# A change to a kernel

A Trainium2 kernel in Tile. Each change is traced through the code before it is run; then its result is given, and at the end why.

## The inputs

The reference program's inputs, by name, type and shape:

~~~text
L0_attn_hidden_states: float32 [4, 256, 256]
L0_attn_w_qkv: float32 [768, 256]
L0_attn_q_norm_w: float32 [256]
L0_attn_k_norm_w: float32 [256]
L0_attn_w_o: float32 [256, 256]
L0_ffn_w_up_q: int32 [1024, 256]
L0_ffn_w_up_scale: float32 [1024, 4]
L0_ffn_b_up: float32 [1024]
L0_ffn_w_up_lora_a: float32 [256, 16]
L0_ffn_w_up_lora_b: float32 [16, 1024]
L0_ffn_w_down_q: int32 [256, 1024]
L0_ffn_w_down_scale: float32 [256, 16]
L0_ffn_b_down: float32 [256]
L0_ffn_w_down_lora_a: float32 [1024, 16]
L0_ffn_w_down_lora_b: float32 [16, 256]
L1_attn_W_xproj: float32 [160, 256]
L1_attn_b_xproj: float32 [160]
L1_attn_W_dt: float32 [256, 128]
L1_attn_b_dt: float32 [256]
L1_attn_A_log: float32 [256, 16]
L1_ffn_ln1_w: float32 [256]
L1_ffn_ln2_w: float32 [256]
L1_ffn_Wq: float32 [256, 4096]
L1_ffn_Wk: float32 [256, 512]
L1_ffn_Wv: float32 [256, 512]
L1_ffn_Wo: float32 [4096, 256]
L1_ffn_Wr: float32 [256, 32]
L1_ffn_expert_bias: float32 [32]
L1_ffn_Wg: float32 [32, 256, 128]
L1_ffn_Wu: float32 [32, 256, 128]
L1_ffn_Wd: float32 [32, 128, 256]
L1_ffn_Wsg: float32 [256, 128]
L1_ffn_Wsu: float32 [256, 128]
L1_ffn_Wsd: float32 [128, 256]
~~~

## The kernel

This version passes the check below. Parts that the changes do not touch are left out, as marked.

~~~python
import math
from contextlib import ExitStack
import concourse.bass as bass
from concourse import mybir
from concourse.masks import make_identity
from concourse._compat import with_exitstack
F32 = mybir.dt.float32
I32 = mybir.dt.int32
BF16 = mybir.dt.bfloat16
AF = mybir.ActivationFunctionType
ALU = mybir.AluOpType
AX = mybir.AxisListType
SYNC = mybir.DependencyInfo(mybir.DependencyClass.Sync, mybir.DependencyReason.DATA)
P = 128
B = 4
S = 256
D = 256
ORDER = mybir.DependencyInfo(mybir.DependencyClass.NoSync, mybir.DependencyReason.SCHED_ONLY)
NT = B * S // P
BIG = 1e30
NH0 = 16
HD0 = 16
FF = 1024
DR = 128
NS = 16
NH = 32
KVH = 4
HD = 128
NE = 32
TOPK = 8
CAP = B * S
FEWEST = B * S * TOPK // P
TILES = FEWEST + NE - 1
EARLY = ((B - 1) * S * TOPK - NE * (P - 1)) // P
ROW = D + NE + 1
SUMS = 4
PAIRS = NH // 2
OPEN_AT = 26
@with_exitstack
def block_kernel(ctx: ExitStack, tc, out, a):
    nc = tc.nc
    V, A, G, T = nc.vector, nc.scalar, nc.gpsimd, nc.tensor
    const = ctx.enter_context(tc.tile_pool(name="const", bufs=1, side="left"))
    stat = ctx.enter_context(tc.tile_pool(name="stat", bufs=4, side="left"))
    l1w = ctx.enter_context(tc.tile_pool(name="l1w", bufs=1, side="left"))
    gen = ctx.enter_context(tc.tile_pool(name="gen", bufs=8, side="left"))
    dram = ctx.enter_context(tc.tile_pool(name="dram", bufs=1, space=bass.MemoryType.DRAM))
    psum = ctx.enter_context(tc.tile_pool(name="psum", bufs=2, space=bass.MemoryType.PSUM))
    def ps(name, tag="w"):
        return psum.tile([P, 512], F32, tag=tag, name=name, bufs=6 if tag == "w" else 2)
    def g2(name, dtype=F32):
        return gen.tile([P, 512], dtype, tag="g2", name=name)
    def halves(t):
        return t.rearrange("p (t d) -> p t d", t=2)
    def load(pool, src, shape, name, dtype=F32, bufs=None):
        t = pool.tile(shape, dtype, tag=name, name=name, bufs=bufs)
        nc.sync.dma_start(out=t, in_=src)
        return t
    A.preload_act_table_set("natural_log_exp_and_others")
    x = const.tile([P, NT, D], F32, tag="x", name="x")
    x_dram = a["x"].rearrange("(t p) d -> p t d", p=P)
    def load_x(b):
        nc.sync.dma_start(out=x[:, 2 * b : 2 * b + 2, :], in_=x_dram[:, 2 * b : 2 * b + 2, :])
    load_x(0)
    early = ExitStack()
    l0w = early.enter_context(tc.tile_pool(name="l0w", bufs=1, side="right"))
    wqkv = load(l0w, a["wqkvT"].rearrange("(c p) n -> p c n", p=P), [P, 2, 3 * D], "wqkv")
    rc0 = load(l0w, a["rope0c"].rearrange("p (t k d) -> p t k d", t=2, k=2), [P, 2, 2, HD0], "rc0")
    rs0 = load(l0w, a["rope0s"].rearrange("p (t k d) -> p t k d", t=2, k=2), [P, 2, 2, HD0], "rs0")
    qkw = load(l0w, a["qkw"].partition_broadcast(P), [P, 2 * D], "qkw")
    wo0 = l0w.tile([P, NH0 // 4, D], F32, tag="wo0", name="wo0")
    ident = const.tile([P, P], F32, tag="ident", name="ident")
    make_identity(nc, ident)
    masks = const.tile([P, 4 * P], F32, tag="masks", name="masks")
    G.memset(masks, 0.0)
    for c in (1, 3):
        G.affine_select(
            out=masks[:, c * P : (c + 1) * P], in_=masks[:, c * P : (c + 1) * P],
            pattern=[[-1, P]], compare_op=ALU.is_ge, fill=BIG, base=0, channel_multiplier=1,
        )
    G.affine_select(
        out=masks[:, 2 * P : 3 * P], in_=masks[:, 2 * P : 3 * P],
        pattern=[[1, P]], compare_op=ALU.is_gt, fill=BIG, base=0, channel_multiplier=-1,
    )
    mask_first = masks[:, P : 2 * P]
    mask_window = masks[:, 2 * P : 4 * P]
    mask_causal = masks[:, 0 : 2 * P]
    ones16 = const.tile([P, P], BF16, tag="ones16", name="ones16")
    before16 = const.tile([P, P], BF16, tag="before16", name="before16")
    G.memset(ones16, 1.0)
    G.memset(before16, 1.0)
    G.affine_select(
        out=before16, in_=before16, pattern=[[1, P]], compare_op=ALU.is_gt, fill=0.0,
        base=0, channel_multiplier=-1,
    )
    part = const.tile([P, 1], F32, tag="part", name="part")
    parti = const.tile([P, 1], I32, tag="parti", name="parti")
    G.iota(parti, pattern=[[0, 1]], base=0, channel_multiplier=1)
    G.tensor_copy(part, parti)
    enum = const.tile([P, NE], F32, tag="enum", name="enum")
    enumi = const.tile([P, NE], I32, tag="enumi", name="enumi")
    G.iota(enumi, pattern=[[1, NE]], base=0, channel_multiplier=0)
    G.tensor_copy(enum, enumi)
    base1 = const.tile([P, NE], F32, tag="base1", name="base1")
    V.tensor_scalar(base1, enum, float(CAP), 1.0, ALU.mult, ALU.add)
    ones_ne = const.tile([P, NE], F32, tag="ones_ne", name="ones_ne")
    V.memset(ones_ne, 1.0)
    chosen = const.tile([P, NE], F32, tag="chosen", name="chosen")
    V.memset(chosen, 0.0)
    slots = dram.tile([NE * CAP, ROW], F32, tag="slots", name="slots")
    sums = [dram.tile([CAP + P, D], F32, tag=f"sum{j}", name=f"sum{j}") for j in range(SUMS)]
    def rsqrt(ve, n, name):
        y = stat.tile([P, n], F32, tag=f"rsq_y{n}", name=f"{name}_y")
        t = stat.tile([P, n], F32, tag=f"rsq_t{n}", name=f"{name}_t")
        r = stat.tile([P, n], F32, tag=f"rsq_r{n}", name=f"{name}_r")
        A.activation(t, ve, AF.Ln)
        A.activation(y, t, AF.Exp, scale=-0.5)
        V.tensor_tensor(t, y, y, ALU.mult)
        V.tensor_tensor(t, t, ve, ALU.mult)
        V.tensor_scalar(t, t, -0.5, 1.5, ALU.mult, ALU.add)
        V.tensor_tensor(r, y, t, ALU.mult)
        return r
    def layer_norm(dst, src, name):
        st = stat.tile([P, 2, 6], F32, tag="ln_st", name=f"{name}_st")
        mv = stat.tile([P, 2, 2], F32, tag="ln_mv", name=f"{name}_mv")
        ve = stat.tile([P, 2], F32, tag="ln_ve", name=f"{name}_ve")
        for t in range(2):
# ... lines 128 to 135 left out
    def rms_scale(src, eps, name):
        ss = stat.tile([P, 2], F32, tag="rms_ss", name=f"{name}_ss")
        ve = stat.tile([P, 2], F32, tag="rms_ve", name=f"{name}_ve")
        junk = g2(f"{name}_junk")
        for t in range(2):
            A.activation(junk[:, 0:D], src[:, t, :], AF.Square, accum_out=ss[:, t : t + 1])
        V.tensor_scalar(ve, ss, 1.0 / D, eps, ALU.mult, ALU.add)
        return rsqrt(ve, 2, name)
    def transposed(src, name):
        pt = halves(ps(name))
        for t in range(2):
            for c in range(2):
                T.transpose(
                    pt[:, c, t * P : (t + 1) * P], src[:, t, c * P : (c + 1) * P], ident
                )
        return pt
    def rows(b):
        return x[:, 2 * b : 2 * b + 2, :]
    w_up = l0w.tile([P, 2, FF], F32, tag="w_up", name="w_up")
    w_dn = l0w.tile([P, FF // P, D], F32, tag="w_dn", name="w_dn")
    def dequantise(deq):
# ... lines 157 to 163 left out
        for c in range(2):
            for h in range(2):
                cols = slice(h * 512, (h + 1) * 512)
                q = deq.tile([P, 512], I32, tag=f"upq{c}_{h}", name=f"upq{c}_{h}")
                s = deq.tile([P, 512], F32, tag=f"ups{c}_{h}", name=f"ups{c}_{h}")
                nc.sync.dma_start(out=q, in_=a["upq"][c * P : (c + 1) * P, cols])
                for j in range(2):
                    nc.sync.dma_start(
                        out=s[j * 64 : (j + 1) * 64, :],
                        in_=a["ups"][2 * c + j, cols].partition_broadcast(64),
                    )
                parts.append((q, s))
        for k in range(4):
            q = halves(deq.tile([P, 512], I32, tag=f"dnq{k}", name=f"dnq{k}"))
            s = halves(deq.tile([P, 512], F32, tag=f"dns{k}", name=f"dns{k}"))
# ... lines 179 to 186 left out
        for c in range(2):
            for h in range(2):
                cols = slice(h * 512, (h + 1) * 512)
                q, s = parts[2 * c + h]
                V.scalar_tensor_tensor(s, q, -7.5, s, ALU.add, ALU.mult)
                pl = ps(f"lora_up{c}_{h}")
                T.matmul(pl, up_a[:, c * P : (c + 1) * P], up_b[:, cols], start=True, stop=True)
                V.tensor_tensor(w_up[:, c, cols], s, pl, ALU.add)
                yield
        for k in range(4):
# ... lines 197 to 199 left out
            for i in range(2):
                r = 2 * k + i
                T.matmul(pl[:, i, :], dn_a[:, r * P : (r + 1) * P], dn_b, start=True, stop=True)
            V.tensor_tensor(w_dn[:, 2 * k : 2 * k + 2, :], s, pl, ALU.add)
            yield
    l0 = early.enter_context(tc.tile_pool(name="l0", bufs=1, side="right"))
    sets = []
    def l0_set(pool):
        i = len(sets)
        qpads = [pool.tile([P, NH0, 32], F32, tag=f"qpad{t}", name=f"qpad{i}_{t}") for t in range(2)]
        kpads = [pool.tile([P, NH0, 32], F32, tag=f"kpad{t}", name=f"kpad{i}_{t}") for t in range(2)]
        v = pool.tile([P, 2, NH0, 32], F32, tag="v", name=f"l0_v{i}")
        for pad in kpads:
            G.memset(pad, -1.0)
        for pad in qpads:
            G.memset(pad, 0.0)
        G.memset(v, 0.0)
        G.memset(v[:, :, :, HD0 : HD0 + 1], 1.0)
        sets.append({"pool": pool, "qpads": qpads, "kpads": kpads, "v": v})
    def l0_project(b, seq):
        xn = halves(g2(f"l0_xn{b}"))
        layer_norm(xn, rows(b), f"l0_ln{b}")
        yield
        pT = transposed(xn, f"l0_pT{b}")
        xT = halves(g2(f"l0_xT{b}"))
        A.copy(xT, pT)
        kept = sets[min(b, 1)]
        pool, qpads, kpads, v_sb = kept["pool"], kept["qpads"], kept["kpads"], kept["v"]
        qT = pool.tile([P, NH0 // 4, S], F32, tag="qkT", name=f"l0_qT{b}", bufs=2)
        kT = pool.tile([P, NH0 // 4, S], F32, tag="qkT", name=f"l0_kT{b}", bufs=2)
        def products(t):
            tok = slice(t * P, (t + 1) * P)
            pqk = ps(f"l0_pqk{b}_{t}")
            pv = ps(f"l0_pv{b}_{t}")[:, :D]
            for c in range(2):
                T.matmul(pqk, xT[:, c, tok], wqkv[:, c, 0 : 2 * D], start=c == 0, stop=c == 1)
            for c in range(2):
                T.matmul(pv, xT[:, c, tok], wqkv[:, c, 2 * D :], start=c == 0, stop=c == 1)
            A.copy(v_sb[:, t, :, 0:HD0], pv.rearrange("p (h d) -> p h d", h=NH0))
            return pqk, rms_scale(halves(pqk), 1e-6, f"l0_rms{b}_{t}")
        def rotate(t, pqk, r):
            qn = g2(f"l0_qn{b}_{t}").rearrange("p (k h d) -> p k h d", k=2, h=NH0)
            qf = qn.rearrange("p k h d -> p k (h d)")
            for k in range(2):
                V.scalar_tensor_tensor(
                    qf[:, k, :], pqk[:, k * D : (k + 1) * D], r[:, k : k + 1],
                    qkw[:, k * D : (k + 1) * D], ALU.mult, ALU.mult,
                )
            t1 = g2(f"l0_t1{b}_{t}").rearrange("p (k h d) -> p k h d", k=2, h=NH0)
            t2 = g2(f"l0_t2{b}_{t}").rearrange("p (k h d) -> p k h d", k=2, h=NH0)
            half = HD0 // 2
            def table(tab, lo, n):
                return tab[:, t, :, lo : lo + n].unsqueeze(2).to_broadcast([P, 2, NH0, n])
            V.tensor_tensor(t1, qn, table(rc0, 0, HD0), ALU.mult)
            V.tensor_tensor(t2[:, :, :, 0:half], qn[:, :, :, half:], table(rs0, 0, half), ALU.mult)
            V.tensor_tensor(
                t2[:, :, :, half:], qn[:, :, :, 0:half], table(rs0, half, half), ALU.mult
            )
            for k, pad in ((0, qpads[t]), (1, kpads[t])):
                G.tensor_tensor(pad[:, :, 0:HD0], t1[:, k], t2[:, k], ALU.add)
        def turn_both(t):
            tok = slice(t * P, (t + 1) * P)
            turn_heads(qT[:, :, tok], qpads[t], f"l0_ptr{b}_{t}_0", V.tensor_copy)
            turn_heads(kT[:, :, tok], kpads[t], f"l0_ptr{b}_{t}_1", A.copy)
        yield
        p0 = products(0)
        yield
        rotate(0, *p0)
        p1 = products(1)
        yield
        rotate(1, *p1)
        yield
        turn_both(0)
        yield
        turn_both(1)
        yield
        seq.update(qT=qT, kT=kT, v=v_sb, pads=qpads)
    def turn_heads(dst, pad, name, copy):
        ptr = ps(name).rearrange("p (j t) -> p j t", j=4)
        src = pad.rearrange("p (j h) d -> p j (h d)", j=4)
        for j in range(4):
            T.transpose(ptr[:, j, :], src[:, j, :], ident)
        copy(dst, ptr)
    def l0_pair(u):
        return [(2 * u + i, 32 * ((2 * u + i) % 4)) for i in range(2)], u // 2
    def l0_lowest(b, u, seq):
        pair, j = l0_pair(u)
        qT, kT = seq["qT"], seq["kT"]
        scs = [ps(f"l0_sc{b}_{h}") for h, _ in pair]
        for q, cols in ((0, slice(0, P)), (1, slice(P, 3 * P))):
            for (h, r0), sc in zip(pair, scs):
                rows_ = slice(r0, r0 + HD0)
                T.matmul(
                    sc[:, cols], qT[rows_, j, q * P : (q + 1) * P],
                    kT[rows_, j, 0 : cols.stop - cols.start], start=True, stop=True,
                )
        for (h, _), sc in zip(pair, scs):
            junk = l0.tile([P, 3 * P], F32, tag="junk", name=f"l0_junk{b}_{h}", bufs=1)
            for t, cols, mask in ((0, slice(0, P), mask_first), (1, slice(P, 3 * P), mask_window)):
                V.tensor_tensor_reduce(
                    junk[:, cols], sc[:, cols], mask, 1.0, 3.0e38,
                    ALU.add, ALU.min, seq["pads"][t][:, h, HD0 : HD0 + 1],
                )
    def l0_softmax(b, u, seq):
        pair, j = l0_pair(u)
        qT, kT = seq["qT"], seq["kT"]
        scs = [ps(f"l0_sT{b}_{h}") for h, _ in pair]
        for k, cols in ((0, slice(0, 3, 2)), (1, slice(1, 2))):
            for (h, r0), sc in zip(pair, scs):
                rows_ = slice(r0, r0 + HD0 + 1)
                T.matmul(
                    sc.rearrange("p (c q) -> p c q", c=4)[:, cols, :],
                    kT[rows_, j, k * P : (k + 1) * P], qT[rows_, j, k * P :],
                    start=True, stop=True,
                )
        pr = l0.tile([P, 6, P], F32, tag="pr", name=f"l0_pr{b}_{u}", bufs=3)
        for i, sc in enumerate(scs):
            A.activation(
                pr[:, i::2, :], sc[:, 0 : 3 * P].rearrange("p (c q) -> p c q", c=3),
                AF.Exp, scale=-1.0,
            )
        G.affine_select(
            out=pr[:, 0:4, :], in_=pr[:, 0:4, :], pattern=[[0, 4], [1, P]],
            compare_op=ALU.is_ge, fill=0.0, base=0, channel_multiplier=-1,
        )
        G.affine_select(
            out=pr[:, 4:6, :], in_=pr[:, 4:6, :], pattern=[[0, 2], [-1, P]],
            compare_op=ALU.is_gt, fill=0.0, base=0, channel_multiplier=1,
        )
        return pr
    def l0_values(b, u, seq, pr):
        pair, j = l0_pair(u)
        av, v_sb = seq["av"], seq["v"]
        for k in range(2):
            for i, (h, r0) in enumerate(pair):
                T.matmul(
                    av[r0 : r0 + 32, j % 2, k * P :], v_sb[:, k, h, :],
                    pr[:, i::4, :] if k == 0 else pr[:, 2 + i, :],
                    start=k == 0, stop=k == 1, skip_group_check=True,
                )
    def l0_divide(b, j2, seq):
        o, oT = g2(f"l0_o{b}_{j2}"), g2(f"l0_oT{b}_{j2}")
        A.copy(o, seq["av"].rearrange("p j q -> p (j q)"))
        den = ps(f"l0_den{b}_{j2}")
        T.matmul(den, spread, o, start=True, stop=True)
        V.reciprocal(oT, den)
        V.tensor_tensor(oT, oT, o, ALU.mult)
        seq[j2] = halves(oT)
    def l0_close(b, seq):
        po = halves(ps(f"l0_po{b}"))
        for t in range(2):
            for j in range(4):
                T.matmul(
                    po[:, t, :], seq[j // 2][:, j % 2, t * P : (t + 1) * P], wo0[:, j, :],
                    start=j == 0, stop=j == 3,
                )
        V.tensor_tensor(rows(b), rows(b), po, ALU.add)
    def l0_attention(b):
        seq = {}
        yield from l0_project(b, seq)
        for u in range(NH0 // 2):
            l0_lowest(b, u, seq)
            yield
        for t in range(2):
            turn_heads(
                seq["qT"][:, :, t * P : (t + 1) * P], seq["pads"][t], f"l0_ptr{b}_{t}_2",
                V.tensor_copy if t == 0 else A.copy,
            )
        prs = {}
        for u in range(NH0 // 2 + 2):
            if u < NH0 // 2:
                prs[u] = l0_softmax(b, u, seq)
            if u >= 2:
                i = u - 2
                if i % 4 == 0:
                    seq["av"] = halves(ps(f"l0_av{b}_{i // 4}", "acc"))
                l0_values(b, i, seq, prs.pop(i))
                if i % 4 == 3:
                    l0_divide(b, i // 4, seq)
            yield
        l0_close(b, seq)
    def feed_forward(b):
        xn = halves(g2(f"ff_xn{b}"))
        layer_norm(xn, rows(b), f"ff_ln{b}")
        yield
        pT = transposed(xn, f"ff_pT{b}")
        xT = halves(g2(f"ff_xT{b}"))
        A.copy(xT, pT)
        G.tensor_tensor(rows(b), rows(b), b_dn.unsqueeze(1).to_broadcast([P, 2, D]), ALU.add)
        yield
        NF = FF // P
        hTs = {}
        for f2 in range(NF // 2 + 1):
            if f2 < NF // 2:
                pu = halves(ps(f"ff_pu{b}_{f2}"))
                hT = halves(l0.tile([P, 2 * S], F32, tag="hT", name=f"ff_hT{b}_{f2}", bufs=2))
                for i in range(2):
                    f = 2 * f2 + i
                    for c in range(2):
                        T.matmul(
                            pu[:, i, :], w_up[:, c, f * P : (f + 1) * P], xT[:, c, :],
                            start=c == 0, stop=c == 1,
                        )
# ... lines 403 to 408 left out
            if f2 > 0:
                for i in range(2):
                    f = 2 * f2 - 2 + i
                    for t in range(2):
                        T.matmul(
                            pd[:, t, :], hTs[f2 - 1][:, i, t * P : (t + 1) * P], w_dn[:, f, :],
                            start=f == 0 and t == 0, stop=f == NF - 1 and t == 1,
                            skip_group_check=True,
                        )
            yield
        V.tensor_tensor(rows(b), rows(b), pd, ALU.add)
    def scan(b):
# ... lines 421 to 436 left out
        bc = sw.tile([96, S], BF16, tag="bc", name=f"sm_bc{b}", bufs=2)
# ... lines 438 to 444 left out
        dt = halves(sw.tile([P, 2 * S], F32, tag="dt", name=f"sm_dt{b}"))
        u = halves(sw.tile([P, 2 * S], F32, tag="u", name=f"sm_u{b}"))
# ... lines 447 to 449 left out
        for c in range(2):
            T.matmul(pd[:, c, :], wdt[:, c * P : (c + 1) * P], dr, start=True, stop=True)
        for c in range(2):
            A.activation(z[:, c, :], pd[:, c, :], AF.Identity, bias=bdt[:, c : c + 1])
# ... lines 454 to 464 left out
        y = sw.tile([P, 2, S], F32, tag="y", name=f"sm_y{b}")
        for n in range(NS):
            pbc = halves(ps(f"sm_pbc{b}_{n}"))
            for i in range(2):
                k = i * NS + n
                T.matmul(
                    pbc[:, i, :], sel[:, k : k + 1].to_broadcast([96, P]), bc,
                    start=True, stop=True,
                )
            da = decays[n % 3]
# ... lines 475 to 478 left out
            w = sw.tile([P, 2, S], F32, tag="w", name=f"sm_w{b}_{n}")
            V.tensor_tensor(w, u, pbc[:, 0:1, :].to_broadcast([P, 2, S]), ALU.mult)
            hs = sw.tile([P, 2, S], F32, tag="hs", name=f"sm_h{b}_{n}")
            V.tensor_tensor_scan(
# ... lines 483 to 485 left out
            hc = y if n == 0 else sw.tile([P, 2, S], F32, tag="hc", name=f"sm_hc{b}_{n}", bufs=2)
            V.tensor_tensor(hc, hs, pbc[:, 1:2, :].to_broadcast([P, 2, S]), ALU.mult)
            if n > 0:
                G.tensor_tensor(y, y, hc, ALU.add)
            yield
        yield
        py = halves(ps(f"sm_py{b}"))
        for t in range(2):
            for c in range(2):
                T.transpose(
                    py[:, t, c * P : (c + 1) * P], y[:, c, t * P : (t + 1) * P], ident
                )
        V.tensor_tensor(rows(b), rows(b), py, ALU.add)
    def rope(src, which, name):
        n = src.shape[1]
        cos = rope1[:, 2 * which, :]
        sin = rope1[:, 2 * which + 1, :]
        t1 = halves(l1.tile([P, 2 * S], F32, tag="t", name=f"{name}_t1", bufs=3))[:, :n, :]
        t2 = halves(l1.tile([P, 2 * S], F32, tag="t", name=f"{name}_t2", bufs=3))[:, :n, :]
        dst = l1.tile([P, n, S], F32, tag=f"rot{n}", name=f"{name}_rot", bufs=2)
        V.tensor_tensor(t1, src, cos.unsqueeze(1).to_broadcast([P, n, S]), ALU.mult)
        for lo, hi in ((0, 64), (64, 0)):
            V.tensor_tensor(
                t2[lo : lo + 64], src[hi : hi + 64],
                sin[hi : hi + 64].unsqueeze(1).to_broadcast([64, n, S]), ALU.mult,
            )
        G.tensor_tensor(dst, t1, t2, ALU.add)
        return dst
    def open1(b):
        xn = l1.tile([P, 2, D], F32, tag="xn", name=f"at_xn{b}", bufs=2)
# ... lines 516 to 522 left out
        hT = l1.tile([P, 2, S], F32, tag="hT", name=f"at_hT{b}", bufs=2)
# ... lines 524 to 526 left out
        v_sb = l1.tile([P, 2, KVH * HD], F32, tag="v", name=f"at_v{b}", bufs=2)
# ... lines 528 to 536 left out
    def keys(b, g, hT):
        pk = ps(f"at_pk{b}_{g}")[:, :S].unsqueeze(1)
        for c in range(2):
            T.matmul(
                pk[:, 0, :], wk[:, c, g * HD : (g + 1) * HD], hT[:, c, :],
                start=c == 0, stop=c == 1,
            )
        return rope(pk, 1, f"at_k{b}_{g}")
    wq_dram = a["Wq"].rearrange("(c p) n -> p c n", p=P)
    wo_dram = a["Wo"].rearrange("(h p) n -> p h n", p=P)
    def queries(b, h0, hT):
        wq = l1.tile([P, 2, 2 * HD], F32, tag="wq", name=f"at_wq{b}_{h0}", bufs=3)
        nc.sync.dma_start(out=wq, in_=wq_dram[:, :, h0 * HD : (h0 + 2) * HD])
        pq = halves(ps(f"at_pq{b}_{h0}"))
        for i in range(2):
            for c in range(2):
                T.matmul(
                    pq[:, i, :], wq[:, c, i * HD : (i + 1) * HD], hT[:, c, :],
                    start=c == 0, stop=c == 1,
                )
        return rope(pq, 0, f"at_q{b}_{h0}")
    def outputs(b, h0):
        wo = l1.tile([P, 2, D], F32, tag="wo", name=f"at_wo{b}_{h0}", bufs=4)
        nc.sync.dma_start(out=wo, in_=wo_dram[:, h0 : h0 + 2, :])
        return wo
    scaled = []
    def softmax1(b, h0, qT, kT):
        nm = f"{b}_{h0}"
        low = stat.tile([P, 4], F32, tag="at_low", name=f"at_low{nm}")
        den = stat.tile([P, 4], F32, tag="at_den", name=f"at_den{nm}")
        rden = stat.tile([P, 4], F32, tag="at_rden", name=f"at_rden{nm}")
        prs = []
        spans = ((0, slice(0, P), mask_first), (1, slice(P, 3 * P), mask_causal))
        for i in range(2):
            sc = ps(f"at_sc{nm}_{i}")
            T.matmul(sc[:, 0:P], qT[:, i, 0:P], kT[:, 0, 0:P], start=True, stop=True)
            T.matmul(sc[:, P : 3 * P], qT[:, i, P:S], kT[:, 0, :], start=True, stop=True)
            pr = l1.tile([P, 3 * P], F32, tag="pr", name=f"at_pr{nm}_{i}", bufs=5)
            for t, cols, mask in spans:
                k = 2 * i + t
                V.tensor_tensor_reduce(
                    pr[:, cols], sc[:, cols], mask, 1.0, 3.0e38,
                    ALU.add, ALU.min, low[:, k : k + 1],
                )
                A.activation(
                    pr[:, cols], pr[:, cols], AF.Exp, scale=-1.0,
                    bias=low[:, k : k + 1], accum_out=den[:, k : k + 1],
                )
            prs.append(pr)
        V.reciprocal(rden, den)
        for i in range(2):
            for t, cols, _ in spans:
                k = 2 * i + t
                if t == 0:
                    scaled.append(G.tensor_scalar(
                        prs[i][:, cols], prs[i][:, cols], rden[:, k : k + 1], None, ALU.mult
                    ).ins)
                else:
                    A.activation(
                        prs[i][:, cols], prs[i][:, cols], AF.Copy, scale=rden[:, k : k + 1]
                    )
        return prs
    def flip1(b, h0, prs):
# ... lines 600 to 602 left out
        for i in range(2):
            for t in range(2):
                T.transpose(
                    pa[:, i, t * P : (t + 1) * P], prs[i][:, t * P : (t + 1) * P], ident
                )
        for i in range(2):
            T.transpose(pb[:, i, :], prs[i][:, 2 * P :], ident)
        pT0 = l1.tile([P, 2, S], F32, tag="pT0", name=f"at_pT0{nm}", bufs=2)
        pT1 = l1.tile([P, 2, P], F32, tag="pT1", name=f"at_pT1{nm}", bufs=2)
# ... lines 612 to 614 left out
    def values1(b, h0, v_sb, pT):
        nm, g = f"{b}_{h0}", h0 // (NH // KVH)
        cols = slice(g * HD, (g + 1) * HD)
        pav = halves(ps(f"at_pav{nm}"))
        T.matmul(pav, v_sb[:, 0, cols], pT[0], start=True, stop=False)
        T.matmul(pav[:, :, P:], v_sb[:, 1, cols], pT[1], start=False, stop=True)
        oT = l1.tile([P, 2, S], F32, tag="oT", name=f"at_oT{nm}", bufs=2)
        A.copy(oT, pav)
        return oT
    def project1(h0, po, oT, wo):
        for i in range(2):
            for t in range(2):
                T.matmul(
                    po[:, t, :], oT[:, i, t * P : (t + 1) * P], wo[:, i, :],
                    start=h0 + i == 0 and t == 0, stop=h0 + i == NH - 1 and t == 1,
                    skip_group_check=True,
                )
    zero = l1w.tile([P, ROW], F32, tag="zero", name="zero")
    G.memset(zero, 0.0)
    def zeros():
        fills = [slots[e * CAP : (e + 1) * CAP, :] for e in range(NE)]
        fills += [t[:, :] for t in sums]
        for dst in fills:
            n = dst.shape[0] // P
            nc.sync.dma_start(
                out=dst.rearrange("(p k) d -> p k d", k=n),
                in_=zero[:, 0 : dst.shape[1]].unsqueeze(1).to_broadcast([P, n, dst.shape[1]]),
            )
            yield
    def close1(b, xn, po):
# ... lines 645 to 647 left out
        row = l1w.tile([P, 2, ROW], F32, tag="row", name=f"mo_row{b}", bufs=2)
# ... lines 649 to 655 left out
        yield
        yield from route(b, row)
    def plan(nm, n, early):
        def small(name, n=NE, dtype=F32):
            return end[0].tile([P, n], dtype, tag=f"plan_{name}", name=f"{nm}_{name}", bufs=1)
        c16 = stat.tile([P, NE], BF16, tag="mo_chosen16", name=f"{nm}_c16", bufs=1)
        V.tensor_copy(c16, chosen)
        pc = ps(f"{nm}_pc")[:, 0:NE]
        T.matmul(pc, ones16, c16, start=True, stop=True)
        yield
        count, tiles, cum, junk = small("count"), small("tiles"), small("cum"), small("junk")
        ti = small("ti", dtype=I32)
        ex, one = small("ex", 1), small("one")
# ... lines 669 to 679 left out
        yield
        V.tensor_scalar(junk, cum, part, None, ALU.is_le)
        V.tensor_reduce(ex, junk, AX.X, ALU.add)
        V.tensor_scalar(one, enum, ex, None, ALU.is_equal)
        yield
        V.tensor_tensor(cum, cum, tiles, ALU.subtract)
        if early:
            V.tensor_scalar(taken, cum, -1.0, float(EARLY), ALU.mult, ALU.add)
            V.tensor_scalar(taken, taken, 0.0, None, ALU.max)
            V.tensor_tensor(taken, taken, tiles, ALU.min)
        else:
            V.tensor_tensor(cum, cum, taken, ALU.subtract)
        yield
        V.tensor_tensor(junk, one, cum, ALU.mult)
        V.tensor_reduce(j, junk, AX.X, ALU.add)
        V.tensor_tensor(j, part, j, ALU.subtract)
        V.tensor_scalar(j, j, float(P), None, ALU.mult)
# ... lines 697 to 700 left out
        else:
            live = small("live", 1)
            V.tensor_tensor(junk, one, count, ALU.mult)
            V.tensor_reduce(used, junk, AX.X, ALU.add)
            V.tensor_scalar(live, ex, float(NE) - 0.5, None, ALU.is_lt)
            V.tensor_tensor(vals[:, 1:2], ex, live, ALU.mult)
# ... lines 707 to 712 left out
        for q in range(rows_of):
            T.matmul(
                pv[:, q, :], vals[:, q : q + 1].to_broadcast([P, P]), ident[:, 0:n],
                start=True, stop=True,
            )
        yield
        which = end[0].tile([P, n], F32, tag=f"{nm}_which", name=f"{nm}_which", bufs=1)
        V.tensor_copy(which, pv[:, 1, :])
        regs = end[0].tile([1, 2, n], I32, tag=f"{nm}_regs", name=f"{nm}_regs", bufs=1)
# ... lines 722 to 727 left out
        arm = end[0].tile([1, 1], I32, tag="arm", name="arm", bufs=1)
        V.tensor_scalar(arm, total[0:1], float(EARLY - FEWEST), None, ALU.add)
        yield
        lo = end[0].tile([P, n], F32, tag="lo", name="lo", bufs=1)
        hi = end[0].tile([P, n], F32, tag="hi", name="hi", bufs=1)
# ... lines 733 to 737 left out
    taken = stat.tile([P, NE], F32, tag="taken", name="taken", bufs=1)
    LATE = -(-(TILES - EARLY) // 4) * 4
    tables, end = [], []
    scatters = []
    def route(b, row):
        nm = f"mo{b}"
        def small(name, shape=(P, 2, NE), dtype=F32):
            return stat.tile(list(shape), dtype, tag=f"mo_{name}", name=f"{nm}_{name}", bufs=1)
        pl = ps(f"{nm}_pl")[:, 0 : 2 * NE].rearrange("p (t e) -> p t e", t=2)
        for t in range(2):
            tok = slice((2 * b + t) * P, (2 * b + t + 1) * P)
            for c in range(2):
                T.matmul(pl[:, t, :], tT[:, c, tok], wr[:, c, :], start=c == 0, stop=c == 1)
        score, biased, left = small("score"), small("biased"), small("left")
        mask, mask16 = small("mask"), small("mask16", dtype=BF16)
        chosen16 = small("chosen16", (P, NE), BF16)
        wt, slot = row[:, :, D : D + NE], small("slot")
# ... lines 755 to 758 left out
        V.reciprocal(score, score)
        V.tensor_tensor(biased, score, eb.unsqueeze(1).to_broadcast([P, 2, NE]), ALU.add)
        for t in range(2):
            V.max(top[:, t, :], biased[:, t, :])
            V.match_replace(left[:, t, :], top[:, t, :], biased[:, t, :], -3.0e38)
        V.tensor_tensor(mask, left, biased, ALU.not_equal)
        V.tensor_copy(mask16, mask)
        V.tensor_copy(chosen16, chosen)
        V.tensor_tensor(wt, mask, score, ALU.mult)
        V.tensor_reduce(tot, wt, AX.X, ALU.add)
        V.reciprocal(rtot, tot)
        V.tensor_tensor(wt, wt, rtot.unsqueeze(2).to_broadcast([P, 2, NE]), ALU.mult)
        yield
        rank = ps(f"{nm}_rank")[:, 0 : 2 * NE].rearrange("p (t e) -> p t e", t=2)
        for t in range(2):
            T.matmul(rank[:, t, :], before16, mask16[:, t, :], start=True, stop=False)
            if t == 1:
                T.matmul(rank[:, t, :], ones16, mask16[:, 0, :], start=False, stop=False)
            T.matmul(rank[:, t, :], ones16, chosen16, start=False, stop=True)
        for t in range(2):
            V.tensor_tensor(chosen, chosen, mask[:, t, :], ALU.add)
        V.tensor_tensor(slot, rank, base1.unsqueeze(1).to_broadcast([P, 2, NE]), ALU.add)
        V.tensor_tensor(slot, slot, mask, ALU.mult)
        at = small("at", (P, 2, TOPK), I32)
        for t in range(2):
            V.max(tops[:, t, :], slot[:, t, :])
            V.tensor_scalar(at[:, t, :], tops[:, t, :], -1.0, None, ALU.add)
            V.tensor_scalar(
                row.bitcast(I32)[:, t, D + NE :], part, float((2 * b + t) * P), None, ALU.add
            )
        if b == B - 2:
            for _ in plan("early", EARLY, True):
                pass
        for t in range(2):
            for k in range(TOPK):
                inst = G.indirect_dma_start(
                    out=slots, out_offset=bass.IndirectOffsetOnAxis(ap=at[:, t, k : k + 1], axis=0),
                    in_=row[:, t, :], in_offset=None,
                ).ins
# ... lines 798 to 801 left out
                tc.add_manual_dep(inst, scaled[-1].name, ORDER, reason="spreads the transfers")
# ... lines 803 to 808 left out
        for _ in open1(0):
# ... lines 810 to 841 left out
    def chain(*streams):
        for s in streams:
            yield from s
    def timed(stream, *pieces):
        marks = [lo + (hi - lo) * i / n for lo, hi, n in pieces for i in range(n)]
        return [stream, marks, 0, False]
    def play(must, may=()):
        live = [e for e in (*must, *may) if not e[3]]
        while any(e in live for e in must):
            one = min(live, key=lambda e: e[1][min(e[2], len(e[1]) - 1)])
            one[2] += 1
            if next(one[0], live) is live:
                live.remove(one)
                one[3] = True
    b_up = load(l0w, a["bup"], [P, FF // P], "b_up")
    b_dn = load(l0w, a["bdn"].partition_broadcast(P), [P, D], "b_dn")
    spread = l0.tile([P, 4, 32], F32, tag="spread", name="spread")
    for r in range(4):
        G.tensor_copy(
            spread[:, r, :], ident[:, 32 * r + HD0 : 32 * r + HD0 + 1].to_broadcast([P, 32])
        )
    spread = spread.rearrange("p r c -> p (r c)")
    G.memset(wo0, 0.0)
    for r in range(4):
        nc.sync.dma_start(
            out=wo0[32 * r : 32 * r + HD0], in_=a["woT"].rearrange("(j r d) n -> r d j n", r=4, d=HD0)[r]
        )
    tT = const.tile([P, 2, B * S], F32, tag="tT", name="tT")
    for b in range(1, B):
        load_x(b)
    wx = l1w.tile([P, 2, DR + 96], F32, tag="wx", name="wx")
    bx2 = l1w.tile([96, 1], F32, tag="bx2", name="bx2")
    sel = l1w.tile([96, 2 * NS], BF16, tag="sel", name="sel")
    na = l1w.tile([P, 2, NS], F32, tag="na", name="na")
    decays = [
        l1w.tile([P, 2, S], F32, tag=f"decay{i}", name=f"decay{i}") for i in range(3)
    ]
    with tc.tile_pool(name="deq", bufs=1, side="left") as deq:
        l0_set(deq)
        l0_set(l0)
        first = l0_attention(0)
        ready = dequantise(deq)
        second = l0_attention(1)
        play(
            [timed(first, (0, 24, 27)), timed(ready, (1, 21, 10))],
            [timed(second, (12, 36, 27))],
        )
    wx_dram = a["wxT"].rearrange("(c p) n -> p c n", p=P)
# ... lines 890 to 907 left out
    for q in range(0, 96, 32):
        G.tensor_copy(sel[q : q + 32], ident[q : q + 32, q : q + 32])
    A.activation(na, alog, AF.Exp)
    V.tensor_scalar(na, na, -1.0, None, ALU.mult)
# ... lines 912 to 914 left out
    for c in range(2):
        T.matmul(
            pln2[:, c * P : (c + 1) * P], ln2c[:, c : c + 1].to_broadcast([P, P]), ident,
            start=True, stop=True,
        )
    ln2 = l1w.tile([P, D], F32, tag="ln2", name="ln2")
    A.copy(ln2, pln2)
    late = ExitStack()
    l1 = late.enter_context(tc.tile_pool(name="l1", bufs=2, side="left"))
    scans = ExitStack()
    sw = scans.enter_context(tc.tile_pool(name="ssm", bufs=1, side="left"))
    upper = {b: chain(feed_forward(b), scan(b)) for b in range(B)}
    heads = {1: second, 2: l0_attention(2), 3: l0_attention(3)}
    def drained(stream):
        for _ in stream:
            pass
    def sequence(b):
        for i in range(1, b + 1):
            drained(heads[i])
        yield from upper[b]
    def following(b):
        for i in range(1, b):
            drained(heads[i])
        yield from heads[b]
    def lower():
        pairs = attention()
        drained(after[0])
        for b in range(B):
            for i in range(PAIRS):
                if i == OPEN_AT // 2 and b + 1 < B:
                    drained(after[b + 1])
                if b == B - 1 and i == 0:
                    early.close()
                    scans.close()
                    wres = ctx.enter_context(tc.tile_pool(name="wres", bufs=1, side="right"))
                    end.append(ctx.enter_context(tc.tile_pool(name="end", bufs=1, side="right")))
                    end.append(ctx.enter_context(tc.tile_pool(name="rows", bufs=9, side="right")))
                    wgu.append(wres.tile([P, 2, NE, 2 * P], F32, tag="wgu", name="wgu"))
# ... lines 953 to 972 left out
    after = {b: sequence(b) for b in range(B)}
# ... lines 974 to 986 left out
    def shared():
        sgw, suw, sdw = shared_w
        acts = []
        for h in range(2):
            cols = slice(h * 512, (h + 1) * 512)
            pg, pu = ps(f"pg{h}"), ps(f"pu{h}")
            for c in range(2):
                T.matmul(pg, sgw[:, c, :], tT[:, c, cols], start=c == 0, stop=c == 1)
            for c in range(2):
                T.matmul(pu, suw[:, c, :], tT[:, c, cols], start=c == 0, stop=c == 1)
            act = g2(f"act_s{h}")
            A.activation(act, pg, AF.Silu)
# ... lines 999 to 1001 left out
        for t in range(0, NT, 2):
            pd = ps(f"pd{t}", "acc")
            for k in range(2):
                T.matmul(
                    halves(pd)[:, k, :],
                    acts[t // 4][:, ((t + k) % 4) * P : ((t + k) % 4 + 1) * P], sdw,
                    start=True, stop=True,
                )
            V.tensor_tensor(x[:, t : t + 2, :], x[:, t : t + 2, :], halves(pd), ALU.add)
            yield
    late.close()
    moe = ctx.enter_context(tc.tile_pool(name="moe", bufs=2, side="left", reuse_waits="tile"))
    first_row, weights = {}, {}
    homes, banks = {}, []
    def work(i, shape, name, tag, bufs, dtype=F32):
        if (tag, i % bufs) not in homes:
            homes[tag, i % bufs] = moe.tile(shape, dtype, tag=f"{tag}{i % bufs}", name=name, bufs=1)
        return homes[tag, i % bufs]
    def bank(i, name, which):
        if not banks:
            return ps(name, "acc" if which == 3 else "w")
        return banks[2 * which + i % 2]
    def table(i):
        return (tables[0], i) if i < EARLY else (tables[1], i - EARLY)
    def slots_in(i):
        if i % 4 == 0:
            (regs, *_), k0 = table(i)
            _, first = nc.values_load_multi_w_load_instructions(
                regs[0:1, 0, k0 : k0 + 4], engines=[mybir.EngineType.SP],
                min_val=0, max_val=(NE - 1) * CAP + CAP - P,
# ... lines 1032 to 1038 left out
            for k in range(4):
                first_row[i + k], weights[i + k] = first[k], off[k]
        if i < FEWEST:
            g = end[1].tile([P, ROW], F32, tag="xg", name=f"xg{i}", bufs=9)
# ... lines 1043 to 1047 left out
        for s in scatters[: (B - 1) * 2 * TOPK] if i < EARLY else scatters:
            tc.add_manual_dep(inst, s.name, SYNC, reason="reads rows that were scattered")
        return g
    def flip(i, g):
        pT = halves(bank(i, f"mx_pT{i}", 0)[:, 0 : 2 * P])
        for c in range(2):
            T.transpose(pT[:, c, :], g[:, c * P : (c + 1) * P], ident)
        xT = work(i, [P, 2, P], f"mx_xT{i}", "xT", 3, F32)
        A.copy(xT, pT)
        return xT
    def gate(i, xT):
        pgu = bank(i, f"mx_pgu{i}", 1)[:, 0 : 2 * P]
        for c in range(2):
            T.matmul(
                pgu, xT[:, c, :],
                wgu[0][:, c, :, :].rearrange("p e n -> p (e n)")[:, bass.ds(weights[i], 2 * P)],
                start=c == 0, stop=c == 1,
            )
        sg = work(i, [P, P], f"mx_sg{i}", "sg", 3, F32)
        A.activation(sg, pgu[:, 0:P], AF.Silu)
        return sg, pgu
    def weigh(i, g):
        (_, which, lo, hi, _), k = table(i)
        junk = work(i, [P, NE], f"mx_wj{i}", "wj", 2, F32)
        w = work(i, [P, 1], f"mx_w{i}", "w", 3, F32)
        V.scalar_tensor_tensor(
            junk, enum, which[:, k : k + 1], g[:, D : D + NE], ALU.is_equal, ALU.mult, accum_out=w
        )
        at = work(i, [P, 1], f"at{i}", "at", 16, I32)
        if i < EARLY:
            V.tensor_copy(at, g.bitcast(I32)[:, D + NE :])
        else:
            V.tensor_scalar(
                at, g.bitcast(I32)[:, D + NE :], lo[:, k : k + 1], hi[:, k : k + 1],
                ALU.max, ALU.min,
            )
        return w, at
    def activate(i, sg, pgu, w):
        act = work(i, [P, P], f"mx_act{i}", "ac", 3, F32)
        V.scalar_tensor_tensor(act, sg, w, pgu[:, P:], ALU.mult, ALU.mult)
        return act
    def turn(i, act):
        pa = bank(i, f"mx_pa{i}", 2)[:, 0:P]
        T.transpose(pa, act, ident)
        return pa
    def turned(i, pa):
        aT = work(i, [P, P], f"mx_aT{i}", "aT", 3, F32)
        A.copy(aT, pa)
        return aT
    def down(i, aT):
        po = bank(i, f"mx_po{i}", 3)[:, 0:D]
        T.matmul(
            po, aT, wd.rearrange("p e n -> p (e n)")[:, bass.ds(weights[i], D)],
            start=True, stop=True,
        )
        return po
    def slots_out(i, po, at):
        o = work(i, [P, D], f"mx_o{i}", "o", 5, F32)
        V.tensor_copy(o, po)
        G.indirect_dma_start(
            out=sums[i % SUMS], out_offset=bass.IndirectOffsetOnAxis(ap=at, axis=0),
            in_=o, in_offset=None, compute_op=ALU.add,
        )
    ahead = {i: slots_in(i) for i in range(8)}
    last = ExitStack()
    wd = last.enter_context(tc.tile_pool(name="downs", bufs=1, side="left")).tile(
# ... lines 1114 to 1162 left out
    ends = ctx.enter_context(tc.tile_pool(name="ends", bufs=4, side="left"))
    out_dram = out.rearrange("(t p) d -> p t d", p=P)
    for t in range(0, NT, 2):
        two = slice(t, t + 2)
        parts = ends.tile([P, SUMS, 2, D], F32, tag="parts", name=f"parts{t}")
# ... lines 1168 to 1175 left out
_OUTS = [((B, S, D), "float32")]
# ... lines 1177 to 1179 left out
    def angles(d, n):
        inv = f32(1.0) / f32(10000.0) ** (np.arange(0, d, 2, dtype=f32) / f32(d))
        return np.arange(n, dtype=f32)[:, None] * inv[None, :]
# ... lines 1183 to 1186 left out
    def by_token(t):
        t = np.stack([t * k0, t], 1).astype(f32)
        return np.ascontiguousarray(t.reshape(2, P, 2, HD0).transpose(1, 0, 2, 3)).reshape(P, -1)
# ... lines 1190 to 1195 left out
def kernel(**inputs):
# ... lines 1197 to 1202 left out
    def by_part(v):
        return v.reshape(-1, P).T
    def pairs(w):
        return w.reshape(NE // 2, 2, 2, P, P).transpose(0, 3, 1, 2, 4)
# ... lines 1207 to 1249 left out
    for name, v in host.items():
        v = _np.ascontiguousarray(v)
        arrays[f"in_{name}_dram"] = v
        args[name] = nc.dram_tensor(
            f"in_{name}_dram", v.shape, _mybir.dt.from_np(v.dtype), kind="ExternalInput"
        ).ap()
    shape, dtype = _OUTS[0]
    out = nc.dram_tensor(
# ... lines 1258 to 1264 left out
~~~

## The check

Each version is built for the chip and then run in the instruction-level simulator with its race detector on. The run must end, and the outputs must be finite and agree with the reference within bounds. A version can fail by a data race, a semaphore race, a deadlock, NaN or inf, wrong values, a read of memory that it has not written, or a refusal by the build. The simulator fills memory that was never written with NaN and refuses most reads of bytes that still belong to an earlier tile. Tile gives a tile its slot at its first write; tiles of one tag take their slots in the order in which the code first writes them, while other ready work may be reordered; a deadlock over slots is found when the kernel is built.

## Change 1, to the kernel above

~~~diff
--- before.py
+++ after.py
@@ -83,8 +83,11 @@
         pattern=[[1, P]], compare_op=ALU.is_gt, fill=BIG, base=0, channel_multiplier=-1,
     )
     mask_first = masks[:, P : 2 * P]
-    mask_window = masks[:, 2 * P : 4 * P]
     mask_causal = masks[:, 0 : 2 * P]
+    ident16 = const.tile([P, P], BF16, tag="ident16", name="ident16")
+    masks16 = const.tile([P, 3 * P], BF16, tag="masks16", name="masks16")
+    V.tensor_copy(ident16, ident)
+    V.tensor_copy(masks16, masks[:, P:])
     ones16 = const.tile([P, P], BF16, tag="ones16", name="ones16")
     before16 = const.tile([P, P], BF16, tag="before16", name="before16")
     G.memset(ones16, 1.0)
@@ -286,20 +289,28 @@
         pair, j = l0_pair(u)
         qT, kT = seq["qT"], seq["kT"]
         scs = [ps(f"l0_sc{b}_{h}") for h, _ in pair]
+        for sc in scs:
+            T.matmul(
+                sc[:, 0 : 3 * P], ident16, masks16, start=True, stop=False, skip_group_check=True
+            )
         for q, cols in ((0, slice(0, P)), (1, slice(P, 3 * P))):
             for (h, r0), sc in zip(pair, scs):
                 rows_ = slice(r0, r0 + HD0)
                 T.matmul(
                     sc[:, cols], qT[rows_, j, q * P : (q + 1) * P],
-                    kT[rows_, j, 0 : cols.stop - cols.start], start=True, stop=True,
+                    kT[rows_, j, 0 : cols.stop - cols.start],
+                    start=False, stop=True, skip_group_check=True,
                 )
         for (h, _), sc in zip(pair, scs):
-            junk = l0.tile([P, 3 * P], F32, tag="junk", name=f"l0_junk{b}_{h}", bufs=1)
-            for t, cols, mask in ((0, slice(0, P), mask_first), (1, slice(P, 3 * P), mask_window)):
-                V.tensor_tensor_reduce(
-                    junk[:, cols], sc[:, cols], mask, 1.0, 3.0e38,
-                    ALU.add, ALU.min, seq["pads"][t][:, h, HD0 : HD0 + 1],
-                )
+            V.tensor_reduce(
+                seq["low"][:, h, :], sc[:, 0 : 3 * P].rearrange("p (c k) -> p c k", c=3),
+                AX.X, ALU.min,
+            )
+    def l0_lowered(seq):
+        low = seq["low"]
+        at = slice(HD0, HD0 + 1)
+        V.tensor_copy(seq["pads"][0][:, :, at], low[:, :, 0:1])
+        V.tensor_tensor(seq["pads"][1][:, :, at], low[:, :, 1:2], low[:, :, 2:3], ALU.min)
     def l0_softmax(b, u, seq):
         pair, j = l0_pair(u)
         qT, kT = seq["qT"], seq["kT"]
@@ -357,9 +368,11 @@
     def l0_attention(b):
         seq = {}
         yield from l0_project(b, seq)
+        seq["low"] = l0.tile([P, NH0, 3], F32, tag="low", name=f"l0_low{b}", bufs=2)
         for u in range(NH0 // 2):
             l0_lowest(b, u, seq)
             yield
+        l0_lowered(seq)
         for t in range(2):
             turn_heads(
                 seq["qT"][:, :, t * P : (t + 1) * P], seq["pads"][t], f"l0_ptr{b}_{t}_2",
~~~

### Trace

1. The diff, hunk by hunk.
- Hunk 1: drops `mask_window`; adds `ident16` [P, P] and `masks16` [P, 3P], BF16, pool `const`, filled by VectorE from `ident` and `masks[:, P:]`.
- Hunk 2: in `l0_lowest`, one new matmul per `sc` (tag "w", 6 slots) writes columns 0:384 with start=True; the score matmuls become start=False; `junk` and two `tensor_tensor_reduce` give way to one `tensor_reduce` into `seq["low"][:, h, :]`; new `l0_lowered` fills column HD0 of both q pads.
- Hunk 3: `low` [P, 16, 3] F32, pool `l0`, tag "low", bufs=2; `l0_lowered(seq)` runs after the u loop.

2. Hunk 1, contents. Does `masks16` line up with the old masks? `masks[:, P:]` is columns 128:512. Its block 0 is `masks[:, P:2P]`, the old `mask_first`; blocks 1 and 2 are `masks[:, 2P:4P]`, the old `mask_window`. The old code paired them with `sc` columns 0:128 and 128:384, the same positions as `sc[:, 0 : 3 * P]`. `make_identity`, `G.memset(masks, 0.0)` and the three `affine_select` calls precede both copies in program order, so Tile sees them as writers. BF16 has the fp32 exponent range, so 1e30 stays finite, rounded by under 0.4%; 0 and 1 are exact. The only printed use of `mask_window` was in the removed lines; `softmax1` uses `mask_first` and `mask_causal`. Several functions are partly left out, and their lines are not guessed at.

3. Space. `const` grows by 256 + 768 = 1024 bytes per partition. `l0` loses `junk` (384 × 4 = 1536) and gains 2 × 192 = 384. While `early` is open the net is 128 bytes less. After `early.close()` the left side stays 1024 bytes larger, beside `wres`, `end`, `moe` and `downs`; that total cannot be formed from the printed lines. This is an open, small risk of refusal.

4. The mask matmul's operands. Stationary `ident16` [128, 128] and moving `masks16` [128, 384] are both BF16 in SBUF from partition 0. The output is fp32, 384 columns, 1536 bytes inside one 2 KiB bank. The result is `ident16.T @ masks16` = `masks16`; 0 × 1e30 is 0, so no NaN arises. The output dtype is F32, so the accumulation is not low precision.

5. Written bits, u = 0. Pair is heads 0 and 1, r0 = 0 and 32, j = 0, banks A and B. The Trainium skill, "PSUM — Partial Sum Buffer", states that a start matmul clears the bits of the whole bank over the quadrants it writes, then sets them on its own columns, and that a later matmul without start adds where the bit is set. The mask matmul has M = 128, so all four quadrants of A get bits on columns 0:384; likewise B. Then q = 0 adds head 0 into A[0:128] with `kT[0:16, 0, 0:128]`, head 1 into B[0:128]; q = 1 adds into A[128:384] and B[128:384] with `kT[rows_, 0, 0:256]`. No other start touches A or B in between, since each live PSUM tile owns its bank. Each element receives exactly mask + score. `stop=True` on q = 0 changes no bit by the same page, and `skip_group_check=True` stands on all three matmuls of each bank.

6. Row tiles in one bank. Can two different row tiles write bank A at once? Before the change A was written only from rows r0:r0+16. Now it is written by a K = 128 matmul (all four row groups) and then by K = 16 matmuls. TensorE order for u = 0: mask A, mask B, score A (rows 0:16), score B (rows 32:48), score A, score B. The PSUM page warns that two writes from different row tiles "of one tiling mode" into one bank and quadrant collide. The Trainium skill, "TensorE: Matmul & The Clock Gate", states that matmuls start and end in program order and ties their concurrency to distinct row groups. The mask matmul's rows 0:128 include rows 0:16, and mask B, which also fills the whole array, stands between mask A and score A. For bank B: mask B, score A, score B. Score A shares row group 0 with mask B, so it is not a concurrent tile of it, and score B starts after score A. The small-tile writes that may overlap go to different banks: score A to A, score B to B.

7. Middle and last trips. u = 3: heads 6, 7, r0 = 64, 96, j = 1. u = 7: heads 14, 15, r0 = 64, 96, j = 3. In each, one bank sees one small row tile plus the full array, and row groups 2 and 3 lie inside the full array's rows. Across trips, a reused "w" slot is first written by the mask matmul only after Tile releases the earlier tile, which depends on all its accessors. The argument of step 6 holds on all eight trips.

8. Values into `low`. `sc[:, 0:384]` viewed as [P, 3, 128], reduced on X with min, gives [P, 3], matching `low[:, h, :]`. One PSUM input, fp32 SBUF output, legal for VectorE. The read covers only columns 0:384, all written. Over u = 0..7 heads 0..15 are written, all 48 elements per partition, before `l0_lowered`. Old pad 0 held min over block 0; new is `low[:, :, 0:1]`. Old pad 1 held min over 256 columns; new is min of blocks 1 and 2. For query row 127, block 1 (`is_gt`, j − p > 0) is wholly masked and gives about 1e30, but block 2 always holds the diagonal, so the min is a real score. Unmasked elements are 0 + score, exact.

9. `l0_lowered` neighbours. Both inputs of the `tensor_tensor` start at partition 0, so no split-quadrant pair is formed. Shapes are [P, 16, 1] throughout. The writes to pad column 16 come before `turn_heads(..., seq["pads"][t], ...)` in program order, and after the reads of `turn_both`; Tile tracks both edges. The removed reduces carried the writes to column 16 and the `junk` chain; the former are now in `l0_lowered`, the latter has no other reader.

10. Slots. Tag "low" has 2 slots. Sequences 0 and 1 interleave in `play` and take one each. `following` and `sequence` drain `heads[1]` before `heads[2]`, so `l0_lowered` of sequences 0 and 1 is traced before `low2` is first written; `low2` and `low3` follow releases that need nothing later. The "w" tiles are still two per trip, now first written mask A then mask B, freed by one reduce each. No cycle forms.

11. Weighing. No fault is certain on the printed lines. The riskiest new access is the start=False score matmul from a small row tile into a bank just written by the full array; it is closed by `sc[:, 0 : 3 * P], ident16, masks16, start=True`, which sets every bit and spans every row group. Remaining risks, in order: 1024 more bytes in `const` late in the kernel, then a bank conflict flagged on the mixed tile sizes. The version is expected to pass.

Verdict before the run: it passes the check (chance of passing: 77 in 100).

### Result

The version passed the check.

## Why change 1 passed

A near version failed with a data race:

~~~text
PsumBankConflict: PSUM bank conflict (core 0): PE WRITE(l0_sc0_0_362) and the earlier PE WRITE(l0_sc0_0_362) both use PSUM bank 1, partitions 0-31, and nothing orders them: the earlier instruction is PE instruction #37 and engine PE is only synchronized with PE instructions through #26. PSUM collision: two Tensor Engine matmuls from different row tiles (stationary operands at SBUF partitions 0 and 32, tiling mode 32x128) write the same PSUM bank quadrant (partitions 0-127 and 0-127) without ordering. The PE array runs different row tiles of one tiling mode concurrently; on trn2 this is NRT error 1004 (PSUM_COLLISION) at 4 or more fp32 columns per matmul and silently wrong sums at 1-2 columns [cut]
~~~

From that version to this one (the hunks that bear on the fault; one other is left out):

~~~diff
--- before.py
+++ after.py
@@ -286,35 +286,30 @@
     def l0_pair(u):
         return [(2 * u + i, 32 * ((2 * u + i) % 4)) for i in range(2)], u // 2
-    def l0_lowest(b, j, seq):
+    def l0_lowest(b, u, seq):
+        pair, j = l0_pair(u)
         qT, kT = seq["qT"], seq["kT"]
-        first = ps(f"l0_sc{b}_{j}").rearrange("p (h k) -> p h k", h=4)
-        second = [ps(f"l0_sc{b}_{j}_{i}").rearrange("p (h k) -> p h k", h=2) for i in range(2)]
-        T.matmul(
-            first, ident16, masks16[:, 0:P].unsqueeze(1).to_broadcast([P, 4, P]),
-            start=True, stop=False, skip_group_check=True,
-        )
-        for sc in second:
+        scs = [ps(f"l0_sc{b}_{h}") for h, _ in pair]
+        for sc in scs:
             T.matmul(
-                sc, ident16, masks16[:, P:].unsqueeze(1).to_broadcast([P, 2, 2 * P]),
-                start=True, stop=False, skip_group_check=True,
-            )
-        for i in range(4):
-            r = slice(32 * i, 32 * i + HD0)
-            T.matmul(
-                first[:, i, :], qT[r, j, 0:P], kT[r, j, 0:P],
-                start=False, stop=True, skip_group_check=True,
-            )
-        for i in range(4):
-            r = slice(32 * i, 32 * i + HD0)
-            T.matmul(
-                second[i // 2][:, i % 2, :], qT[r, j, P:], kT[r, j, :],
-                start=False, stop=True, skip_group_check=True,
-            )
-        yield
-        for t, h, sc in ((0, 4 * j, first), (1, 4 * j, second[0]), (1, 4 * j + 2, second[1])):
+                sc[:, 0 : 3 * P], ident16, masks16, start=True, stop=False, skip_group_check=True
+            )
+        for q, cols in ((0, slice(0, P)), (1, slice(P, 3 * P))):
+            for (h, r0), sc in zip(pair, scs):
+                rows_ = slice(r0, r0 + HD0)
+                T.matmul(
+                    sc[:, cols], qT[rows_, j, q * P : (q + 1) * P],
+                    kT[rows_, j, 0 : cols.stop - cols.start],
+                    start=False, stop=True, skip_group_check=True,
+                )
+        for (h, _), sc in zip(pair, scs):
             V.tensor_reduce(
-                seq["pads"][t][:, h : h + sc.shape[1], HD0 : HD0 + 1], sc, AX.X, ALU.min
-            )
-        yield
+                seq["low"][:, h, :], sc[:, 0 : 3 * P].rearrange("p (c k) -> p c k", c=3),
+                AX.X, ALU.min,
+            )
+    def l0_lowered(seq):
+        low = seq["low"]
+        at = slice(HD0, HD0 + 1)
+        V.tensor_copy(seq["pads"][0][:, :, at], low[:, :, 0:1])
+        V.tensor_tensor(seq["pads"][1][:, :, at], low[:, :, 1:2], low[:, :, 2:3], ALU.min)
     def l0_softmax(b, u, seq):
         pair, j = l0_pair(u)
~~~

The change could most easily have broken in how the score matmuls share PSUM banks. The line that keeps it right is `scs = [ps(f"l0_sc{b}_{h}") for h, _ in pair]`: each head owns a tile, so each bank is written by one full-array mask matmul and then by a single row tile, `rows_ = slice(r0, r0 + HD0)`.

The near version packed four heads into `first` and wrote `first[:, i, :]` from `r = slice(32 * i, 32 * i + HD0)`, so partitions 0, 32, 64 and 96 fed one bank back to back. The message names `l0_sc0_0_362` and stationary operands at partitions 0 and 32 in tiling mode 32x128, which matches i = 0 and 1 of that loop. `second[i // 2][:, i % 2, :]` has the same fault, two row tiles per bank; the printed message names only the tile `first`.

The rule comes from the message and from the Trainium skill, "PSUM — Partial Sum Buffer": unordered writes from different row tiles of one tiling mode into one bank and quadrant collide. Here the mask matmul uses the whole array, likely a different tiling mode, and its `start=True` over columns 0:384 sets the bits the scores add onto. Behaviour on a chip is not run.

The trace in hindsight. Step 6 decided it: it asked whether two row tiles write one bank and found the small-tile writes split, "score A to A, score B to B". Its claim that shared row groups keep a score matmul from overlapping the mask matmul is an inference; the message's condition, one tiling mode, is the firmer ground. The TensorE order it lists is the order of the code; Tile may reorder other ready work, so mask B standing between mask A and score A is not assured. The result settles both doubts of step 11 for the check: the 1024 extra bytes in `const` fit, and no conflict was flagged on mixed tile sizes. Steps 2, 3 and 10 rested partly on left-out lines: other uses of `mask_window`, the late space total, and the order in which the streams are traced.

To carry over. When a change alters which matmuls write a PSUM tile and the operands are sliced at partitions 0, 32, 64 or 96, list for each bank the start partitions of its writers. Two different row tiles of one tiling mode that write one bank and quadrant need an explicit order; separate banks, as here, avoid it.
